# A change to a kernel

A Trainium2 kernel in Tile. Each change is traced through the code before it is run; then its result is given, and at the end why.

## The inputs

From the reference program:

~~~python
kernel_name = 'mk_gnn_preln_d1_gnn_r8_fca230'
_drawn_inputs = setup_inputs
def setup_inputs(seed: int=0):
    np.random.seed(seed)
    _w = jnp.asarray
    def _rec_inputs():
        import jax
        import jax.numpy as jnp
        _gk = jax.random.key(seed)
        x = -0.000202 + 1 * jax.random.normal(jax.random.fold_in(_gk, 1), (6250, 64), jnp.float32)
        _s = jax.random.randint(jax.random.fold_in(_gk, 2), (100000,), 0, 6250, jnp.int32)
        _d = jax.random.randint(jax.random.fold_in(_gk, 3), (100000,), 0, 6250, jnp.int32)
        _loop = jnp.arange(6250, dtype=jnp.int32)
        src = jnp.concatenate([_s, _d, _loop])
        dst = jnp.concatenate([_d, _s, _loop])
        _o = jnp.argsort(dst, stable=True)
        src = src[_o]
        dst = dst[_o]
        edge_attr_64 = -5.16925e-05 + 1.00005 * jax.random.normal(jax.random.fold_in(_gk, 11), (206250, 64), jnp.float32)
        return (x, src, dst, edge_attr_64)
    x, src, dst, edge_attr_64 = _rec_inputs()
    def _L0_gnn_setup():
        import jax, jax.numpy as jnp
        import numpy as np
        N_NODES = 12500
        N_EDGES = 200000
        D = 64
        key = jax.random.key(seed)
        ks = jax.random.split(key, 7)
        x = jax.random.normal(ks[0], (N_NODES, D), dtype=jnp.float32)
        edge_index = jax.random.randint(ks[1], (2, N_EDGES), 0, N_NODES, dtype=jnp.int64)
        edge_attr = jax.random.normal(ks[2], (N_EDGES, D), dtype=jnp.float32)
        s = 1.0 / np.sqrt(D)
        W1 = jax.random.normal(ks[3], (D, D), dtype=jnp.float32) * s
        b1 = jnp.zeros((D,), dtype=jnp.float32)
        W2 = jax.random.normal(ks[4], (D, D), dtype=jnp.float32) * s
        b2 = jnp.zeros((D,), dtype=jnp.float32)
        return {'x': x, 'edge_index': edge_index, 'edge_attr': edge_attr, 'W1': W1, 'b1': b1, 'W2': W2, 'b2': b2}
    _L0_gnn_all = _L0_gnn_setup()
    _L0_gnn_in = {k: v for k, v in _L0_gnn_all.items() if k in ('W1', 'b1', 'W2', 'b2')}
    del _L0_gnn_all
    return {'x': x, 'src': src, 'dst': dst, 'edge_attr_64': edge_attr_64, 'L0_gnn_W1': _L0_gnn_in['W1'], 'L0_gnn_b1': _L0_gnn_in['b1'], 'L0_gnn_W2': _L0_gnn_in['W2'], 'L0_gnn_b2': _L0_gnn_in['b2']}
def setup_inputs(seed=0):
    import zlib
    import numpy as np
    out = dict(_drawn_inputs(seed))
    spreads = {'L0_gnn_b1': (0.0, 0.8), 'L0_gnn_b2': (0.0, 0.8)}
    factors = {}
    for name, (base, spread) in spreads.items():
        noise = np.random.default_rng([zlib.crc32(name.encode()), seed]).standard_normal(out[name].shape)
        drawn = base * np.exp(spread * noise) if base else spread * noise
        out[name] = jnp.asarray(drawn.astype(out[name].dtype))
    for name, factor in factors.items():
        out[name] = (out[name] * factor).astype(out[name].dtype)
    return out
~~~

## The kernel

This version passes the check below.

~~~python
from contextlib import ExitStack
import concourse.bass as bass
import concourse.tile as tile
from concourse import mybir
from concourse.bass import ds
from concourse.masks import make_identity
from concourse._compat import with_exitstack
F32 = mybir.dt.float32
I32 = mybir.dt.int32
I16 = mybir.dt.int16
BF16 = mybir.dt.bfloat16
F16 = mybir.dt.float16
AF = mybir.ActivationFunctionType
ALU = mybir.AluOpType
AX = mybir.AxisListType
DVE = mybir.EngineType.DVE
N, E, D = 6250, 206250, 64
P = 128
G = 6
GE = P * G
NG = E // GE
TE = E - NG * GE
TP, TG = 71, 6
assert TP * TG == TE
TJ = 3
TD = TJ * P - (TE - P)
C = NG * G
CT = TJ + 1
CP = C + G
W = 32
WB = 512
R = 4
NB = N // (P * R)
TN = N - NB * P * R
EPS = 1e-5
LOOK = 12
AHEAD = 9
LAG = 2
AB = 4
RV = 16
H = 3
PP, RR = 112, 56
NP = PP * RR
assert (PP - 1) * RR < N <= NP
LASTR = N - (PP - 1) * RR
PARTS, BB = 28, 2
assert PARTS * BB == RR
S = 32
Q = PARTS * S // P
XC = 14
RAW = 5
F0 = RAW
KS = (NG + 1 - F0) // 2
assert F0 + 2 * KS == NG + 1
SETS = 3
assert KS % SETS == 0
NCH = KS // SETS
CC = SETS * 2 * H
ROUND = 1.5 * 2 ** 23
BIAS, STEP = 4096, 512
CHECKS = [NG // 4, NG // 2, 3 * NG // 4, NG - 6]
READY = [min(NG, -(-E * P * R * (c + 1) // (N * GE)) + 1) for c in range(NB)]
@with_exitstack
def kernel_body(
    ctx: ExitStack,
    tc: tile.TileContext,
    x: bass.AP,
    src_main: bass.AP,
    src_tail: bass.AP,
    dst_main: bass.AP,
    dst_tail: bass.AP,
    edge_attr: bass.AP,
    w1: bass.AP,
    b1: bass.AP,
    w2: bass.AP,
    b2: bass.AP,
    out: bass.AP,
):
    nc = tc.nc
    ctx.enter_context(tc.manual_schedule())
    const = ctx.enter_context(tc.tile_pool(name="const", bufs=1))
    edge = ctx.enter_context(tc.tile_pool(name="edge", bufs=LOOK))
    work = ctx.enter_context(tc.tile_pool(name="work", bufs=2))
    rank = ctx.enter_context(tc.tile_pool(name="rank", bufs=2))
    dram = ctx.enter_context(tc.tile_pool(name="dram", bufs=1, space=bass.MemoryType.DRAM))
    psum = ctx.enter_context(tc.tile_pool(name="psum", bufs=2, space=bass.MemoryType.PSUM))
    src_sb = const.tile([P, CP], I32, name="src_sb")
    dst_sb = const.tile([P, CP], I32, name="dst_sb")
    FIRST = (F0 + 2 * 2 * SETS) * G
    nc.sync.dma_start(out=src_sb[:, :FIRST], in_=src_main[:, :FIRST])
    ln_stack = ExitStack()
    lnp = ln_stack.enter_context(tc.tile_pool(name="ln", bufs=2))
    x_sb = lnp.tile([PP, RR, D], F32, name="x_sb", bufs=1)
    eps_sb = const.tile([P, 1], F32, name="eps_sb")
    nc.vector.memset(eps_sb, EPS)
    low = PP // 32 * 32
    nc.vector.memset(x_sb[low:PP, LASTR:].rearrange("p r d -> p (r d)"), 0.0)
    for r in range(0, RR, XC):
        nc.sync.dma_start(
            out=x_sb[:PP - 1, r:r + XC].rearrange("p r d -> p (r d)"),
            in_=x[:(PP - 1) * RR, :].rearrange("(p r) d -> p r d", r=RR)[:, r:r + XC].rearrange("p r d -> p (r d)"),
        )
        if r == 0:
            nc.sync.dma_start(out=x_sb[PP - 1:, :LASTR].rearrange("p r d -> p (r d)"),
                              in_=x[(PP - 1) * RR:, :].rearrange("(p r) d -> p (r d)", r=LASTR))
    nc.scalar.dma_start(out=src_sb[:, FIRST:C], in_=src_main[:, FIRST:])
    warm = const.tile([P, 1], F32, name="warm")
    nc.scalar.activation(warm, eps_sb, AF.Sqrt)
    def tail_load(t_sb, tail):
        flat = tail.rearrange("p j -> (p j)")
        nc.scalar.dma_start(out=t_sb[:, CP - CT:CP - 1], in_=flat[:TJ * P].rearrange("(p j) -> p j", j=TJ))
        nc.scalar.dma_start(out=t_sb[:, CP - 1:], in_=flat[TE - P:].rearrange("(p j) -> p j", j=1))
    nc.vector.memset(src_sb[:, C:CP - CT], 0.0)
    nc.vector.memset(dst_sb[:, C:CP - CT], 0.0)
    tail_load(src_sb, src_tail)
    nc.scalar.dma_start(out=dst_sb[:, :C], in_=dst_main)
    tail_load(dst_sb, dst_tail)
    w1_sb = const.tile([P, D], F32, name="w1_sb")
    w2_sb = const.tile([D, D], F32, name="w2_sb")
    b1_sb = const.tile([D, 1], F32, name="b1_sb")
    b2_sb = const.tile([P, D], F32, name="b2_sb")
    ident = lnp.tile([P, P], F32, name="ident", bufs=1)
    make_identity(nc, ident)
    slots = const.tile([P, WB], F32, name="slots")
    nc.gpsimd.iota(slots, pattern=[[1, WB]], base=1, channel_multiplier=0,
                   allow_small_or_imprecise_dtypes=True)
    ones = const.tile([P, P], F32, name="ones")
    nc.vector.memset(ones, 1.0)
    from0 = const.tile([P, S], F32, name="from0")
    nc.gpsimd.iota(from0, pattern=[[1, S]], base=0, channel_multiplier=0, allow_small_or_imprecise_dtypes=True)
    ident_b = const.tile([P, P], BF16, name="ident_b")
    nc.vector.tensor_copy(ident_b, ident)
    ones_b = const.tile([P, P], BF16, name="ones_b")
    nc.vector.memset(ones_b, 1.0)
    upper = const.tile([P, P], BF16, name="upper")
    nc.gpsimd.affine_select(out=upper, in_=ones_b, compare_op=ALU.is_gt, fill=0.0, base=0,
                            pattern=[[1, P]], channel_multiplier=-1)
    ids = const.tile([P, Q], F32, name="ids")
    for j in range(P // S):
        nc.gpsimd.iota(ids[j * S:(j + 1) * S], pattern=[[STEP * (P // S), Q]], base=BIAS + STEP * j,
                       channel_multiplier=1, allow_small_or_imprecise_dtypes=True)
    nodes_of = const.tile([P, BB], F32, name="nodes_of")
    nc.gpsimd.iota(nodes_of, pattern=[[PP, BB]], base=1, channel_multiplier=1, allow_small_or_imprecise_dtypes=True)
    hp = const.tile([PP, RR, 3, D], BF16, name="hp")
    h_rows = dram.tile([NP, D], F32, name="h_rows")
    z = const.tile([P, N + W], F32, name="z")
    nc.vector.memset(z[D:], 0.0)
    nc.vector.memset(z[:D, N:], 0.0)
    def attr_load(ea, g):
        if g < NG:
            nc.sync.dma_start(out=ea.rearrange("p j d -> p (j d)"),
                              in_=edge_attr[g * GE:(g + 1) * GE, :].rearrange("(p j) d -> p (j d)", j=G))
        else:
            nc.sync.dma_start(out=ea[:, G - CT:G - 1].rearrange("p j d -> p (j d)"),
                              in_=edge_attr[C * P:(C + TJ) * P, :].rearrange("(p j) d -> p (j d)", j=TJ))
            nc.sync.dma_start(out=ea[:, G - 1, :], in_=edge_attr[E - P:, :])
    def gather(xg, idx, n, rows):
        for j in range(n):
            nc.gpsimd.indirect_dma_start(
                out=xg[:, j, :], out_offset=None, in_=rows[:, :],
                in_offset=bass.IndirectOffsetOnAxis(ap=idx[:, j:j + 1], axis=0))
    def first_col(g):
        return 0 if g < NG else G - CT
    def pool_cols(g):
        return G - H if g >= F0 else G
    def load(g):
        ea = edge.tile([P, G, D], F32, name="ea")
        attr_load(ea, g)
        lo, hi = first_col(g), pool_cols(g)
        if g < RAW:
            xg = lnp.tile([P, G, D], F32, name="xr", bufs=RAW)
        else:
            xg = edge.tile([P, G - H, D], F32, name="xg")
        gather(xg[:, lo:], src_sb[:, g * G + lo:g * G + hi], hi - lo, x if g < RAW else h_rows)
        return ea, xg
    def cols_of(g):
        return slice(g * G + first_col(g), (g + 1) * G)
    loaded = [load(g) for g in range(RAW)]
    part = const.tile([P, NCH, CC], BF16, name="part")
    node = const.tile([P, NCH, CC], BF16, name="node")
    code = const.tile([P, NCH, CC], F32, name="code")
    of_part = const.tile([P, PARTS], F32, name="of_part")
    nc.vector.tensor_copy(of_part, from0[:, :PARTS])
    def of_sets(t_sb, c0, c1):
        g0, g1 = F0 + c0 * 2 * SETS, F0 + c1 * 2 * SETS
        return t_sb[:, g0 * G:g1 * G].rearrange("p (g j) -> p g j", j=G)[:, :, G - H:]
    def places(c0, c1):
        n = c1 - c0
        src = of_sets(src_sb, c0, c1)
        at = lambda t: t.rearrange("p c (g j) -> p (c g) j", j=H)
        row = lnp.tile([P, n, CC], F32, name="row", bufs=1)
        off = lnp.tile([P, n, CC], F32, name="off", bufs=1)
        second = lnp.tile([P, n, CC], F32, name="second", bufs=1)
        nc.vector.tensor_scalar(at(row), src, 1.0 / RR, 0.5 / RR - 0.5, op0=ALU.mult, op1=ALU.add)
        nc.vector.tensor_scalar(row, row, ROUND, ROUND - 1.0, op0=ALU.add, op1=ALU.subtract)
        nc.vector.scalar_tensor_tensor(at(off), at(row), float(-RR), src, op0=ALU.mult, op1=ALU.add)
        nc.vector.tensor_scalar(second, off, float(PARTS - RR), None, op0=ALU.is_ge)
        nc.vector.scalar_tensor_tensor(off, second, float(-PARTS), off, op0=ALU.mult, op1=ALU.add)
        nc.vector.scalar_tensor_tensor(node[:, c0:c1], second, float(PP), row, op0=ALU.mult, op1=ALU.add)
        nc.vector.tensor_scalar(part[:, c0:c1], off, float(RR), None, op0=ALU.add)
        nc.vector.tensor_scalar(code[:, c0:c1], off, float(STEP), float(BIAS + STEP * RR), op0=ALU.mult, op1=ALU.add)
    spot_rows = dram.tile([NCH * CC, P], BF16, name="spot_rows")
    ats, counts, marks, holds, ranks, spot_i = {}, {}, {}, {}, {}, {}
    def rank_at(c):
        ats[c] = rank.tile([P, CC, PARTS], BF16, name="at")
        nc.vector.tensor_tensor(ats[c], part[:, c].unsqueeze(2).to_broadcast([P, CC, PARTS]),
                                of_part.unsqueeze(1).to_broadcast([P, CC, PARTS]), ALU.is_equal)
    def rank_count(c):
        before = psum.tile([P, 2 * SETS, H, PARTS], F32, name="rows", bufs=2)
        at = ats[c].rearrange("p (g j) m -> p g j m", j=H)
        nc.tensor.matmul(before, upper, at, start=True, stop=False)
        for d in range(1, H):
            nc.tensor.matmul(before[:, :, d:], ones_b, at[:, :, :H - d], start=False, stop=(d == H - 1))
        counts[c] = before.rearrange("p g j m -> p (g j) m")
    def rank_of(c):
        mine = rank.tile([P, CC, PARTS], F16, name="mine", bufs=1)
        nc.vector.tensor_tensor(mine, counts.pop(c), ats[c], ALU.mult)
        ranks[c] = rank.tile([P, CC], F32, name="rank_of")
        nc.vector.tensor_reduce(ranks[c], mine, AX.X, ALU.add)
        spot_i[c] = rank.tile([P, CC], I16, name="spot_i")
        nc.vector.tensor_tensor(spot_i[c], ranks[c], code[:, c], ALU.add)
    def rank_marks(c):
        marks[c] = rank.tile([P, CC, PARTS], BF16, name="marks")
        nc.vector.tensor_tensor(marks[c], ats.pop(c), node[:, c].unsqueeze(2).to_broadcast([P, CC, PARTS]), ALU.mult)
    def rank_holds(c):
        holds[c] = rank.tile([P, CC, S], BF16, name="holds")
        nc.vector.tensor_tensor(holds[c], ranks[c].unsqueeze(2).to_broadcast([P, CC, S]),
                                from0.unsqueeze(1).to_broadcast([P, CC, S]), ALU.is_equal)
    def rank_fits(c):
        mine = of_sets(slot, c, c + 1)
        nc.vector.scalar_tensor_tensor(mine, ranks.pop(c).rearrange("p (g j) -> p g j", j=H), float(S), mine,
                                       op0=ALU.is_lt, op1=ALU.mult)
    def rank_turn(c):
        turned = psum.tile([CC, P], BF16, name="rows", bufs=2)
        nc.tensor.transpose(turned, spot_i.pop(c).bitcast(BF16), ident_b)
        sp = rank.tile([CC, P], BF16, name="sp")
        nc.scalar.copy(sp, turned)
        nc.sync.dma_start(out=spot_rows[c * CC:(c + 1) * CC, :], in_=sp)
    lines = {}
    def source(c):
        ps = psum.tile([PARTS, 2 * SETS, S], F32, name="rows", bufs=2)
        mk, oh = marks.pop(c), holds.pop(c)
        for i in range(2 * SETS):
            for t in range(H):
                nc.tensor.matmul(ps[:, i], mk[:, i * H + t, :], oh[:, i * H + t, :], start=(t == 0), stop=(t == H - 1))
        col = rank.tile([PARTS, 2 * SETS * S], I16, name="source")
        nc.scalar.copy(col, ps.rearrange("m i s -> m (i s)"))
        lines[c] = dram.tile([SETS, PARTS, 2 * S], I16, name="source_row", bufs=3)
        nc.sync.dma_start(out=lines[c].rearrange("k m s -> m k s"), in_=col.rearrange("m (k s) -> m k s", k=SETS))
    def ln_head(r):
        n = XC
        xv = x_sb[:, r:r + n]
        s = lnp.tile([PP, n], F32, name="ln_s")
        nc.vector.tensor_reduce(s, xv, AX.X, ALU.add)
        nc.vector.tensor_scalar_mul(s, s, 1.0 / D)
        nc.vector.tensor_tensor(xv, xv, s.unsqueeze(2).to_broadcast([PP, n, D]), ALU.subtract)
        sq = lnp.tile([PP, n, D], F32, name="ln_sq")
        nc.scalar.activation(sq, xv, AF.Square)
        return r, sq
    def ln_rows(r, sq):
        n = XC
        h = x_sb[:, r:r + n]
        v = lnp.tile([PP, n], F32, name="ln_v")
        nc.vector.tensor_reduce(v, sq, AX.X, ALU.add)
        nc.scalar.activation(v, v, AF.Sqrt, bias=eps_sb[:PP], scale=1.0 / D)
        nc.vector.reciprocal(v, v)
        nc.vector.scalar_tensor_tensor(h, h, 0.0, v.unsqueeze(2).to_broadcast([PP, n, D]),
                                       op0=ALU.max, op1=ALU.mult)
        nc.sync.dma_start(
            out=h_rows.rearrange("(p r) d -> p r d", r=RR)[:, r:r + n].rearrange("p r d -> p (r d)"),
            in_=h.rearrange("p r d -> p (r d)"),
        )
        return r, h
    def ln_turn(r, h):
        zv = z[:D, :NP].rearrange("d (p r) -> d p r", r=RR)
        for i in range(0, XC, 4):
            n = min(4, XC - i)
            pt = psum.tile([D, 4, PP], F32, name="rows", bufs=2)
            for u in range(n):
                nc.tensor.transpose(pt[:, u, :], h[:, i + u, :], ident[:PP, :PP])
            nc.scalar.copy(zv[:, :, r + i:r + i + n], pt[:, :n].rearrange("d u p -> d p u"))
    def ln_parts(r, h):
        hv = hp[:, r:r + XC]
        rest = lnp.tile([PP, XC, D], F32, name="rest")
        nc.scalar.copy(hv[:, :, 0], h)
        yield
        nc.vector.tensor_tensor(rest, h, hv[:, :, 0], ALU.subtract)
        nc.scalar.copy(hv[:, :, 1], rest)
        yield
        nc.vector.tensor_tensor(hv[:, :, 2], rest, hv[:, :, 1], ALU.subtract)
    def combine(xg, ea, n):
        nc.vector.tensor_tensor(xg[:, :n], xg[:, :n], ea[:, :n], ALU.add)
        msg = work.tile([P, G, D], F32, name="msg", bufs=3)
        nc.scalar.activation(msg[:, :n], xg[:, :n], AF.Relu)
        return msg
    left = const.tile([P, CP], I16, name="left")
    flag = const.tile([1, 1], I32, name="flag")
    most = const.tile([P, len(CHECKS)], F32, name="most")
    def find_left(i):
        lo = CHECKS[i - 1] * G if i else 0
        hi = CHECKS[i] * G if i + 1 < len(CHECKS) else CP
        lf, sl = left[:, lo:hi], slot[:, lo:hi]
        nc.vector.tensor_scalar(lf, sl, 1.0, None, op0=ALU.is_lt)
        nc.vector.scalar_tensor_tensor(lf, sl, float(W), lf, op0=ALU.is_gt, op1=ALU.add)
        nc.vector.scalar_tensor_tensor(lf, dst_sb[:, lo:hi], 1.0, lf, op0=ALU.add, op1=ALU.mult)
        if hi == CP:
            nc.vector.memset(left[:TD, CP - 1:], 0.0)
        nc.vector.tensor_reduce(most[:, i:i + 1], lf, AX.X, ALU.max)
        if hi < CP:
            return
        nc.vector.tensor_reduce(most[:, :1], most, AX.X, ALU.max)
        pf = psum.tile([P, R * D], F32, name="rows", bufs=2)
        nc.tensor.matmul(pf[0:1, 0:1], most[:, :1], ones[:, 0:1], start=True, stop=True)
        done = const.tile([1, NG + 1], F32, name="done")
        for c in range(-1, NB):
            to = READY[c + 1] + 1 if c + 1 < NB else NG + 1
            fr = READY[c] + 1 if c >= 0 else 0
            if fr < to:
                nc.vector.memset(done[:, fr:to], float(P * R * (c + 1)))
        nc.vector.tensor_tensor(done, base, done, ALU.is_lt)
        late = const.tile([1, 1], F32, name="late")
        nc.vector.tensor_reduce(late, done, AX.X, ALU.max)
        nc.vector.tensor_tensor(flag, late, pf[0:1, 0:1], ALU.add)
    starts = {}
    def window_start(g):
        if g % RV == 0:
            n = min(RV, NG + 1 - g)
            _, vals = nc.values_load_multi_w_load_instructions(
                dst_sb[0:1, g * G:(g + n - 1) * G + 1:G], engines=(DVE,), min_val=0, max_val=N - 1,
                skip_runtime_bounds_check_because="dst holds numbers of nodes")
            for k, v in enumerate(vals):
                starts[g + k] = v
        return starts.pop(g)
    backs, sources, spots, found, picked, halves, picks = {}, {}, {}, {}, {}, {}, {}
    def source_load(k):
        sources[k] = rank.tile([P, PARTS * 2 * S], I16, name="sources")
        nc.sync.dma_start(out=sources[k][:PP], in_=lines[k // SETS][k % SETS].rearrange("(o m) s -> o (m s)", o=1)
                          .to_broadcast([PP, PARTS * 2 * S]))
    def spot_load(k):
        spots[k] = rank.tile([P, 2 * H * P], BF16, name="spots")
        nc.sync.dma_start(out=spots[k], in_=spot_rows[k * 2 * H:(k + 1) * 2 * H, :]
                          .rearrange("(o t) s -> o (t s)", o=1).to_broadcast([P, 2 * H * P]))
    def find(k, b):
        if b == 0:
            found[k] = hot.tile([P, BB, PARTS, 2, S], BF16, name="found")
        nc.vector.tensor_scalar(found[k][:PP, b].rearrange("p m i s -> p (m i s)"), sources[k][:PP],
                                nodes_of[:PP, b:b + 1], None, op0=ALU.is_equal)
        if b == BB - 1:
            sources.pop(k)
    def back(k, q0, q1):
        if q0 == 0:
            backs[k] = hot.tile([P, Q, 2 * H, P], BF16, name="backs")
        for q in range(q0, q1):
            nc.vector.tensor_scalar(backs[k][:, q].rearrange("p t s -> p (t s)"), spots[k].bitcast(I16),
                                    ids[:, q:q + 1], None, op0=ALU.is_equal)
        if q1 == Q:
            spots.pop(k)
    J = P // S
    def slots_of(k, n0):
        ps = psum.tile([P, 2, 3 * D], F32, name="half", bufs=2)
        for u in range(2):
            i, q = divmod(n0 + u, Q)
            for b in range(BB):
                for j in range(J):
                    m = q * J + j
                    nc.tensor.matmul(ps[j * S:(j + 1) * S, u], found[k][:PP, b, m, i, :],
                                     hp[:, b * PARTS + m].rearrange("p t d -> p (t d)"),
                                     start=(b == 0), stop=(b == BB - 1))
        if n0 == 0:
            picked[k] = hot.tile([P, 2 * Q, 3 * D], BF16, name="picked")
        halves[k, n0] = ps
    def slots_out(k, n0):
        nc.scalar.copy(picked[k][:, n0:n0 + 2], halves.pop((k, n0)))
    def pick(g, cols):
        k, i = divmod(g - F0, 2)
        if cols[0] == 0:
            picks[g] = psum.tile([P, H, D], F32, name="pick", bufs=2)
        for u in cols:
            for q in range(Q):
                for t in range(3):
                    nc.tensor.matmul(picks[g][:, u], backs[k][:, q, i * H + u, :],
                                     picked[k][:, i * Q + q, t * D:(t + 1) * D],
                                     start=(q == 0 and t == 0), stop=(q == Q - 1 and t == 2))
    def norm_edges(xg):
        s = work.tile([P, G], F32, name="raw_s")
        nc.vector.tensor_reduce(s, xg, AX.X, ALU.add)
        nc.vector.tensor_scalar_mul(s, s, 1.0 / D)
        nc.vector.tensor_tensor(xg, xg, s.unsqueeze(2).to_broadcast([P, G, D]), ALU.subtract)
        sq = work.tile([P, G, D], F32, name="msg", bufs=3)
        nc.scalar.activation(sq, xg, AF.Square)
        fill()
        v = work.tile([P, G], F32, name="raw_v")
        nc.vector.tensor_reduce(v, sq, AX.X, ALU.add)
        nc.scalar.activation(v, v, AF.Sqrt, bias=eps_sb, scale=1.0 / D)
        fill()
        nc.vector.reciprocal(v, v)
        nc.vector.scalar_tensor_tensor(xg, xg, 0.0, v.unsqueeze(2).to_broadcast([P, G, D]),
                                       op0=ALU.max, op1=ALU.mult)
    aggs, hots, taken, msgs, banks = {}, {}, {}, {}, []
    def sum_into_z(g):
        at = window_start(g)
        nc.vector.tensor_tensor(z[:, ds(at, W)], z[:, ds(at, W)], aggs.pop(g), ALU.add)
    def one_hot(g):
        lo = first_col(g)
        n = G - lo
        oh = work.tile([P, G, W], F32, name="oh")
        nc.vector.tensor_tensor(
            oh[:, lo:], slot[:, cols_of(g)].unsqueeze(2).to_broadcast([P, n, W]),
            slots[:, :W].unsqueeze(1).to_broadcast([P, n, W]), ALU.is_equal)
        hots[g] = oh
    def enter(g):
        if g <= NG and g not in taken:
            taken[g] = loaded[g] if g < RAW else load(g)
    def messages(g):
        lo, m = first_col(g), pool_cols(g)
        ea, xg = taken.pop(g)
        if g < RAW:
            norm_edges(xg)
        nc.vector.tensor_tensor(ea[:, lo:m], ea[:, lo:m], xg[:, lo:m], ALU.add)
        if m < G:
            nc.vector.tensor_tensor(ea[:, m:], ea[:, m:], picks.pop(g), ALU.add)
        msg = work.tile([P, G, D], F32, name="msg", bufs=3)
        nc.scalar.activation(msg[:, lo:], ea[:, lo:], AF.Relu)
        msgs[g] = msg
    def window_sum(g):
        lo, oh, msg = first_col(g), hots.pop(g), msgs.pop(g)
        if g % AB == 0:
            banks.append(psum.tile([P, AB, W], F32, name="agg", bufs=2))
        pa = banks[-1][:, g % AB]
        for j in range(lo, G):
            i = (j - lo) % 2
            nc.tensor.matmul(pa[i * D:(i + 1) * D], msg[:, j, :], oh[:, j, :], start=(j < lo + 2), stop=(j >= G - 2))
        aggs[g] = pa
    xbs = {}
    def old_rows(c):
        n0 = c * P * R
        p, r = (P, R) if c < NB else (TN, 1)
        xb = work.tile([P, R, D], F32, name="xb")
        nc.sync.dma_start(out=xb[:p, :r].rearrange("p r d -> p (r d)"),
                          in_=x[n0:n0 + p * r, :].rearrange("(p r) d -> p (r d)", r=r))
        return xb
    def hidden(c):
        n0 = c * P * R
        p, r = (P, R) if c < NB else (TN, 1)
        p1 = psum.tile([D, P * R], F32, name="rows", bufs=2)
        nc.tensor.matmul(p1[:, :p * r], w1_sb, z[:, n0:n0 + p * r], start=True, stop=True)
        xb = xbs.pop(c) if c in xbs else old_rows(c)
        h1 = work.tile([D, R, P], F32, name="h1")
        nc.scalar.activation(h1[:, :r, :p], p1[:, :p * r].rearrange("d (p r) -> d r p", r=r), AF.Relu, bias=b1_sb)
        return h1, xb
    def result(c, h1, xb):
        n0 = c * P * R
        p, r = (P, R) if c < NB else (TN, 1)
        p2 = psum.tile([P, R * D], F32, name="rows", bufs=2)
        for k in range(r):
            nc.tensor.matmul(p2[:p, k * D:(k + 1) * D], h1[:, k, :p], w2_sb, start=True, stop=True)
        o = work.tile([P, R, D], F32, name="o")
        nc.scalar.copy(o[:p, :r].rearrange("p r d -> p (r d)"), p2[:p, :r * D])
        return o, xb
    def store(c, o, xb):
        n0 = c * P * R
        p, r = (P, R) if c < NB else (TN, 1)
        nc.vector.tensor_tensor(xb[:p, :r], xb[:p, :r], b2_sb[:p].unsqueeze(1).to_broadcast([p, r, D]), ALU.add)
        nc.vector.tensor_tensor(o[:p, :r], o[:p, :r], xb[:p, :r], ALU.add)
        nc.sync.dma_start(out=out[n0:n0 + p * r, :].rearrange("(p r) d -> p (r d)", r=r),
                          in_=o[:p, :r].rearrange("p r d -> p (r d)"))
    hid, res = {}, {}
    def blocks_behind(g):
        for c in sorted(res):
            store(c, *res.pop(c))
        for c in sorted(hid):
            res[c] = result(c, *hid.pop(c))
        for c in range(NB):
            if READY[c] == g:
                hid[c] = hidden(c)
    def chunk(i, then):
        if i % (2 * SETS) == 0 and 0 <= i // (2 * SETS) < NCH:
            then(i // (2 * SETS))
    def is_set(k):
        return 0 <= k < KS
    def half(g):
        k, i = divmod(g - F0, 2)
        first = ((0, 2), (8, 10))[i]
        later = ((4, 6), (12,))[i]
        now = is_set(k + 1)
        enter(g + AHEAD)
        if i == 0:
            if is_set(k + 3):
                source_load(k + 3)
        elif is_set(k + 3):
            spot_load(k + 3)
        if g >= 1:
            window_sum(g - 1)
        if now:
            for n0 in first:
                slots_of(k + 1, n0)
                slots_out(k + 1, n0)
        if g >= LAG:
            sum_into_z(g - LAG)
            blocks_behind(g - LAG)
        messages(g)
        if g < NG:
            pick(g + 1, (0, 1))
        if now:
            for n0 in later:
                slots_of(k + 1, n0)
                slots_out(k + 1, n0)
        if g < NG:
            pick(g + 1, (2,))
        one_hot(g)
        if i == 0:
            if is_set(k + 1):
                back(k + 1, 4, Q)
            if is_set(k + 2):
                find(k + 2, 0)
        else:
            if is_set(k + 2):
                back(k + 2, 0, 4)
                find(k + 2, 1)
        at = g - F0
        chunk(at + 14, rank_at)
        chunk(at + 13, rank_count)
        chunk(at + 12, rank_of)
        chunk(at + 11, rank_marks)
        chunk(at + 11, rank_turn)
        chunk(at + 10, rank_holds)
        chunk(at + 10, rank_fits)
        chunk(at + 9, source)
        if g in CHECKS:
            find_left(CHECKS.index(g))
    def fill():
        while split:
            if next(split[0], True) is None:
                return
            split.pop(0)
    slot = const.tile([P, CP], I16, name="slot")
    base = const.tile([1, NG + 1], F32, name="base")
    def slots_of_edges():
        nc.vector.tensor_copy(dst_sb[0:1, C:C + 1], dst_sb[0:1, CP - CT:CP - CT + 1])
        nc.vector.tensor_copy(base, dst_sb[0:1, 0:C + 1:G])
        pb = psum.tile([P, P * R], F32, name="rows", bufs=2)
        nc.tensor.matmul(pb[:, :NG + 1], ones[0:1, :], base, start=True, stop=True)
        nc.vector.scalar_tensor_tensor(
            slot[:, :C].rearrange("p (g j) -> p g j", j=G),
            dst_sb[:, :C].rearrange("p (g j) -> p g j", j=G), 1.0,
            pb[:, :NG].unsqueeze(2).to_broadcast([P, NG, G]), op0=ALU.add, op1=ALU.subtract)
        nc.vector.scalar_tensor_tensor(
            slot[:, CP - CT:], dst_sb[:, CP - CT:], 1.0,
            pb[:, NG:NG + 1].to_broadcast([P, CT]), op0=ALU.add, op1=ALU.subtract)
        nc.vector.memset(slot[:TD, CP - 1:], 0.0)
        nc.vector.memset(slot[:, C:CP - CT], 1.0)
    heads, rows = [], []
    places(0, 2)
    rank_at(0)
    rank_count(0)
    for r in range(0, RR, XC):
        heads.append(ln_head(r))
        if r == 0:
            rank_of(0)
            rank_marks(0)
            rank_holds(0)
        if len(heads) > 1:
            rows.append(ln_rows(*heads[-2]))
        if r == XC:
            rank_turn(0)
            source(0)
    rows.append(ln_rows(*heads[-1]))
    split = [ln_parts(*r) for r in rows]
    nc.sync.dma_start(out=w1_sb[:D], in_=w1)
    nc.sync.dma_start(out=w1_sb[D:], in_=w1)
    nc.sync.dma_start(out=w2_sb, in_=w2)
    nc.sync.dma_start(out=b1_sb, in_=b1.rearrange("(d o) -> d o", o=1))
    nc.sync.dma_start(out=b2_sb, in_=b2.rearrange("(o d) -> o d", o=1).to_broadcast([P, D]))
    slots_of_edges()
    for r in rows:
        ln_turn(*r)
    rank_fits(0)
    for g in range(AHEAD):
        enter(g)
    places(2, NCH)
    for k in (0, 1):
        source_load(k)
        spot_load(k)
    for g in range(RAW):
        enter(g + AHEAD)
        messages(g)
        one_hot(g)
        if g == 0:
            rank_at(1)
            rank_count(1)
        if g == 1:
            rank_of(1)
            rank_marks(1)
            rank_turn(1)
        if g == 2:
            rank_holds(1)
            rank_fits(1)
            source(1)
        if g == 3:
            rank_at(2)
            rank_count(2)
        if g >= 1:
            window_sum(g - 1)
        if g > LAG:
            sum_into_z(g - LAG - 1)
    sum_into_z(RAW - LAG - 1)
    while split:
        fill()
    ln_stack.close()
    hot = ctx.enter_context(tc.tile_pool(name="hot", bufs=2))
    find(0, 0)
    find(0, 1)
    back(0, 0, Q)
    for n0 in range(0, 2 * Q, 2):
        slots_of(0, n0)
        slots_out(0, n0)
    source_load(2)
    spot_load(2)
    pick(F0, (0, 1, 2))
    find(1, 0)
    find(1, 1)
    back(1, 0, 4)
    for g in range(F0, NG + 1):
        half(g)
    xbs[NB] = old_rows(NB)
    for c in sorted(hid):
        res[c] = result(c, *hid.pop(c))
    window_sum(NG)
    for c in sorted(res):
        store(c, *res.pop(c))
    for g in range(NG + 1 - LAG, NG + 1):
        sum_into_z(g)
    store(NB, *result(NB, *hidden(NB)))
    def all_windows(msg, lf, n):
        for w in range(0, N, WB):
            wn = min(WB, N - w)
            lw = work.tile([P, G], F32, name="lw")
            nc.vector.tensor_scalar(lw[:, :n], lf, float(w), None, op0=ALU.subtract)
            pw = psum.tile([D, WB], F32, name="rows", bufs=2)
            for j in range(n):
                ow = work.tile([P, WB], F32, name="ow")
                nc.vector.tensor_scalar(ow[:, :wn], slots[:, :wn], lw[:, j:j + 1], None, op0=ALU.is_equal)
                nc.tensor.matmul(pw[:, :wn], msg[:, j, :], ow[:, :wn], start=(j == 0), stop=(j == n - 1))
            nc.vector.tensor_tensor(z[:D, w:w + wn], z[:D, w:w + wn], pw[:, :wn], ALU.add)
    any_left = nc.values_load(flag[0:1, 0:1], min_val=0, max_val=P * N)
    with tc.If(any_left > 0):
        with tc.For_i(0, NG, 1) as i:
            idx = work.tile([P, G], I32, name="idx")
            lf = work.tile([P, G], F32, name="lf")
            nc.vector.tensor_copy(idx, src_sb[:, ds(i * G, G)])
            nc.vector.tensor_copy(lf, left[:, ds(i * G, G)])
            ea = edge.tile([P, G, D], F32, name="ea")
            nc.sync.dma_start(out=ea.rearrange("p j d -> p (j d)"),
                              in_=edge_attr[ds(i * GE, GE), :].rearrange("(p j) d -> p (j d)", j=G))
            xa = hot.tile([P, G, D], F32, name="xa")
            gather(xa, idx, G, h_rows)
            all_windows(combine(xa, ea, G), lf, G)
        ea = edge.tile([P, G, D], F32, name="ea")
        attr_load(ea, NG)
        xa = hot.tile([P, G, D], F32, name="xa")
        gather(xa[:, G - CT:], src_sb[:, CP - CT:], CT, h_rows)
        all_windows(combine(xa[:, G - CT:], ea[:, G - CT:], CT), left[:, CP - CT:], CT)
        for c in range(NB + 1):
            store(c, *result(c, *hidden(c)))
_OUTS = [((N, D), 'float32')]
def kernel(x, src, dst, edge_attr_64, L0_gnn_W1, L0_gnn_b1, L0_gnn_W2, L0_gnn_b2):
    import numpy as _np
    import concourse.bacc as _bacc
    import concourse.tile as _tile
    from concourse import mybir as _mybir
    from concourse.bass_utils import run_bass_kernel_spmd as _run
    def groups(a):
        a = _np.asarray(a)
        main = a[:NG * GE].reshape(NG, P, G).transpose(1, 0, 2).reshape(P, NG * G)
        return main, a[NG * GE:].reshape(TP, TG)
    src_main, src_tail = groups(src)
    dst_main, dst_tail = groups(dst)
    ins = {
        "x": x, "src_main": src_main, "src_tail": src_tail, "dst_main": dst_main, "dst_tail": dst_tail,
        "edge_attr": edge_attr_64, "w1": L0_gnn_W1, "b1": L0_gnn_b1, "w2": L0_gnn_W2, "b2": L0_gnn_b2,
    }
    nc = _bacc.Bacc("TRN2", target_bir_lowering=False, num_devices=1)
    arrays, args = {}, []
    for name, a in ins.items():
        a = _np.ascontiguousarray(a)
        arrays[f"in_{name}_dram"] = a
        args.append(nc.dram_tensor(f"in_{name}_dram", a.shape, _mybir.dt.from_np(a.dtype), kind="ExternalInput").ap())
    for i, (shape, dtype) in enumerate(_OUTS):
        dt = _mybir.dt.from_np(_np.dtype(dtype))
        args.append(nc.dram_tensor(f"out_{i}_dram", shape, dt, kind="ExternalOutput").ap())
    with _tile.TileContext(nc) as tc:
        kernel_body(tc, *args)
    r = _run(nc, [arrays], core_ids=[0])
    got = tuple(r.results[0][f"out_{i}_dram"] for i in range(len(_OUTS)))
    return got[0]
~~~

## The check

Each version is built for the chip and then run in the instruction-level simulator with its race detector on. The run must end, and the outputs must be finite and agree with the reference within bounds. A version can fail by a data race, a semaphore race, a deadlock, NaN or inf, wrong values, a read of memory that it has not written, or a refusal by the build. The simulator fills memory that was never written with NaN and refuses most reads of bytes that still belong to an earlier tile. Tile gives a tile its slot at its first write; tiles of one tag take their slots in the order in which the code first writes them, while other ready work may be reordered; a deadlock over slots is found when the kernel is built.

## Change 1, to the kernel above

~~~diff
--- before.py
+++ after.py
@@ -16,7 +16,7 @@
 DVE = mybir.EngineType.DVE
 N, E, D = 6250, 206250, 64
 P = 128
-G = 6
+G = 8
 GE = P * G
 NG = E // GE
 TE = E - NG * GE
@@ -27,16 +27,16 @@
 C = NG * G
 CT = TJ + 1
 CP = C + G
-W = 32
+W = 48
 WB = 512
 R = 4
 NB = N // (P * R)
 TN = N - NB * P * R
 EPS = 1e-5
-LOOK = 12
-AHEAD = 9
+LOOK = 9
+AHEAD = 6
 LAG = 2
-AB = 4
+AB = 8
 RV = 16
 H = 3
 PP, RR = 112, 56
@@ -48,7 +48,7 @@
 S = 32
 Q = PARTS * S // P
 XC = 14
-RAW = 5
+RAW = 4
 F0 = RAW
 KS = (NG + 1 - F0) // 2
 assert F0 + 2 * KS == NG + 1
@@ -373,14 +373,18 @@
         nc.scalar.copy(picked[k][:, n0:n0 + 2], halves.pop((k, n0)))
     def pick(g, cols):
         k, i = divmod(g - F0, 2)
-        if cols[0] == 0:
-            picks[g] = psum.tile([P, H, D], F32, name="pick", bufs=2)
+        ps, lo = picks[g][len(picks[g]) - 2 + (cols[0] > 0)]
         for u in cols:
             for q in range(Q):
-                for t in range(3):
-                    nc.tensor.matmul(picks[g][:, u], backs[k][:, q, i * H + u, :],
-                                     picked[k][:, i * Q + q, t * D:(t + 1) * D],
-                                     start=(q == 0 and t == 0), stop=(q == Q - 1 and t == 2))
+                nc.tensor.matmul(ps[:, u - lo, :3].rearrange("p t d -> p (t d)"), backs[k][:, q, i * H + u, :],
+                                 picked[k][:, i * Q + q], start=(q == 0), stop=(q == Q - 1))
+    def room(g):
+        ea, m = taken[g][0], G - H
+        picks[g] = []
+        for lo, n in ((0, 2), (2, 1)):
+            ps = psum.tile([P, 2, 4, D], F32, name="pick", bufs=3)
+            nc.scalar.copy(ps[:, :n, 3], ea[:, m + lo:m + lo + n])
+            picks[g].append((ps, lo))
     def norm_edges(xg):
         s = work.tile([P, G], F32, name="raw_s")
         nc.vector.tensor_reduce(s, xg, AX.X, ALU.add)
@@ -396,7 +400,8 @@
         nc.vector.reciprocal(v, v)
         nc.vector.scalar_tensor_tensor(xg, xg, 0.0, v.unsqueeze(2).to_broadcast([P, G, D]),
                                        op0=ALU.max, op1=ALU.mult)
-    aggs, hots, taken, msgs, banks = {}, {}, {}, {}, []
+    aggs, hots, taken, msgs = {}, {}, {}, {}
+    bank = psum.tile([P, AB, W], F32, name="agg", bufs=1)
     def sum_into_z(g):
         at = window_start(g)
         nc.vector.tensor_tensor(z[:, ds(at, W)], z[:, ds(at, W)], aggs.pop(g), ALU.add)
@@ -418,15 +423,14 @@
             norm_edges(xg)
         nc.vector.tensor_tensor(ea[:, lo:m], ea[:, lo:m], xg[:, lo:m], ALU.add)
         if m < G:
-            nc.vector.tensor_tensor(ea[:, m:], ea[:, m:], picks.pop(g), ALU.add)
+            for (ps, at), n in zip(picks.pop(g), (2, 1)):
+                nc.vector.tensor_reduce(ea[:, m + at:m + at + n], ps[:, :n].rearrange("p j t d -> p j d t"), AX.X, ALU.add)
         msg = work.tile([P, G, D], F32, name="msg", bufs=3)
         nc.scalar.activation(msg[:, lo:], ea[:, lo:], AF.Relu)
         msgs[g] = msg
     def window_sum(g):
         lo, oh, msg = first_col(g), hots.pop(g), msgs.pop(g)
-        if g % AB == 0:
-            banks.append(psum.tile([P, AB, W], F32, name="agg", bufs=2))
-        pa = banks[-1][:, g % AB]
+        pa = bank[:, g % AB]
         for j in range(lo, G):
             i = (j - lo) % 2
             nc.tensor.matmul(pa[i * D:(i + 1) * D], msg[:, j, :], oh[:, j, :], start=(j < lo + 2), stop=(j >= G - 2))
@@ -500,6 +504,7 @@
             blocks_behind(g - LAG)
         messages(g)
         if g < NG:
+            room(g + 1)
             pick(g + 1, (0, 1))
         if now:
             for n0 in later:
@@ -616,7 +621,9 @@
         slots_out(0, n0)
     source_load(2)
     spot_load(2)
-    pick(F0, (0, 1, 2))
+    room(F0)
+    pick(F0, (0, 1))
+    pick(F0, (2,))
     find(1, 0)
     find(1, 1)
     back(1, 0, 4)
~~~

### Trace

1. The hunks in order.
- `G = 8`: changes GE, NG, CP, KS, NCH, CHECKS, READY and the shapes of `src_sb`, `dst_sb`, `slot`, `left`, `ea`, `xg`, `xr`, `msg`, `oh`. The line `TP, TG = 71, 6` with its assert is outside the diff.
- `W = 48`, `LOOK = 9`, `AHEAD = 6`, `AB = 8`: window width (`z`, `oh`, "agg"), slots of pool `edge`, load distance, ring of window sums.
- `RAW = 4`: F0, slots of "xr", prologue trips.
- `pick`: no longer allocates; accumulates over q into `ps[:, u - lo, :3]`, 192 columns per matmul.
- New `room`: two PSUM tiles `[P, 2, 4, D]`, tag "pick", `bufs=3`; ScalarE copies `ea` into index 3.
- `bank`: one "agg" tile, `bufs=1`, made once.
- `messages`: `tensor_reduce` from PSUM into `ea`.
- `window_sum`: writes `bank[:, g % AB]`.
- `half` and the prologue: `room` before `pick`.

2. Constants. GE = 1024. 201 × 1024 = 205824, so NG = 201 and TE = 426. 71 × 6 = 426, so `assert TP * TG == TE` holds. With G = 6, 268 × 768 = 205824 too, so the tail is unchanged and TD = 384 − 298 = 86. C = 1608, C × P = 205824, CP = 1616. KS = (202 − 4) // 2 = 99 and 4 + 198 = 202 = NG + 1. 99 % 3 = 0, NCH = 33, CC = 18. All asserts hold.

3. Tail layout. CT = 4, so the tail columns are 1612..1615, `first_col(NG)` = 4 and `pool_cols` = 5. Group 201 gathers column 4 and picks columns 5..7. `xg` is `[P, 5, D]`, and `xg[:, 4:5]` is in range. `attr_load` writes `ea[:, 4:7]` and `ea[:, 7]`. `room(201)` reads `ea[:, 5:7]` and `ea[:, 7:8]`, both written. `nc.vector.memset(src_sb[:, C:CP - CT], 0.0)` covers 1608..1611. FIRST = 16 × 8 = 128, and `places(0, 2)` reads groups 4..15, columns below 128, which lie inside the first load.

4. PSUM banks. "rows" takes 2. "half" is 384 fp32 = 1536 bytes, 2 banks. "pick" is 2 × 4 × 64 × 4 = 2048 bytes, one bank × 3. "agg" is 8 × 48 × 4 = 1536 bytes, 1 bank. The total is 8, and PSUM has 8 banks per partition. It fits exactly. `pb[:, :202]` stays inside 512 columns.

5. SBUF per partition, against the passing version. `edge` was 12 × (1536 + 768) = 27648 and is now 9 × (2048 + 1280) = 29952, +2304. "msg" +1536. "oh" goes from 1536 to 3072, +1536. "xr" goes from 7680 to 8192, +512. "xa" +1024, in `hot`, which opens after `ln` closes. `part`, `node` and `code` shrink by 11 × 18 × 8 = 1584. `base` and `done` shrink by about 540. Net growth is about 4 to 5 KiB.
The total for the `hot` phase: const is about 12.9 (src, dst) + 25.2 (z) + 21.5 (hp) + 6.5 (slot, left) + 4.8 + about 7 = 78 KB. `edge` is 30 KB. `work` is about 6.1 + 3.1 + 2 + 4 + 2 + 4 = 21.5 KB. `rank` is about 2 + 1 + 2 + 2.3 + 7.2 + 3.1 + 1.5 = 19 KB. `hot` is 14.3 + 21.5 + 10.8 + 4.1 = 51 KB. The sum is about 200 KB against roughly 208 KiB = 213 KB, a margin above 5 KiB.

6. `pick` index. `picks[g]` has 2 entries, so the index is `(cols[0] > 0)`. Columns (0, 1) go to entry 0 with lo = 0. Column (2,) goes to entry 1 with lo = 2, and `u - lo` = 0. The output `ps[:, u, :3]` is 192 contiguous fp32 at word u × 256, inside one bank. The moving operand `picked[k][:, i*Q+q]` is `[128, 192]` bf16.

7. Does `start=True` destroy the ScalarE seed or the neighbour? The Trainium skill, PSUM — Partial Sum Buffer, states that the first matmul of a group clears the written-bits of the bank but not the data. The seed at words 192..255 and 448..511 is never a matmul output, so it stays. The u = 0 group ends at q = 6 before u = 1 starts, and matmuls complete in program order, so cleared bits meet no further accumulate. The write is fp32, which is legal for ScalarE into PSUM.

8. The reduce reads `ps[:, :n]` as `p j d t` and sums four words: three parts of h plus `ea`. For n = 1 only index 0 is read, written by `ps[:, :1, 3]` and by `pick(g, (2,))`. Index 1 of the second tile is never written and never read. The reduce has one PSUM input and runs on VectorE. It overwrites `ea[:, 5:8]`, which `room` read earlier, and Tile orders that pair. The result equals the old `ea + picks`.

9. Slots of "pick". `half(g)` runs `messages(g)`, which releases both tiles of g, before `room(g + 1)` writes two new ones. The first new tile takes the third slot. The second waits for the first reduce of `messages(g)`, which is earlier in the code. No cycle forms. `taken[g + 1]` exists: `enter` has covered groups up to 9 after the prologue, and `half(4)` enters 10.

10. Slots of `edge`. `enter(g + 6)` precedes `messages(g)`, so "ea" tiles g..g+6 are live, 7 of 9. In the prologue, `h_rows` is written before `enter(4)`, and groups 0..5 plus 6 at g = 0 give 7. "xr" holds 4 tiles in 4 slots.

11. The single "agg" bank. Can TensorE overwrite a slot before it is read, or collide with VectorE? `window_sum(g - 1)` writes slot (g−1) % 8 and `sum_into_z(g - 2)` then reads slot (g−2) % 8. A slot is reused 8 groups later, long after its read in code order. Both are in one tile and one bank, which Tile serializes between two engines. The two groups of a window use partitions 0..63 and 64..127, different quadrants, each started by `j < lo + 2`. The tail runs j = 4..7, two per half. Prologue: `sum_into_z(0)` at g = 3, `sum_into_z(1)` after the loop, `half(4)` sums group 2. None is skipped.

12. Rank schedule with F0 = 4. The prologue trips g = 0..3 still run the g == 3 work, `rank_at(2)` and `rank_count(2)`. `half(4)` has at = 0, so `rank_of(2)` runs with the "rows" tile of `rank_count(2)` held and one other slot free. No other "rows" allocation falls between them. `one_hot(g)` for chunk c first runs at at = 6c, after `rank_fits(c)` at 6c − 10.

13. Window and READY. There are 33 edges per node, so 1024 edges span about 31 nodes, well under 48. READY[0] = ceil(206250 × 512 / (6250 × 1024)) + 1 = 18, and READY[11] = 199, reached by `blocks_behind(199)` in `half(201)`. `hid[11]` is then finished by the code after the loop. CHECKS end at 195. `find_left(3)` at g = 195 reads `slot` from column 1200 to its end; the last `rank_fits(32)` ran at at = 182, g = 186. A late block or rank overflow sets `flag` and runs the fallback, whose shapes follow G. `z[:, ds(at, W)]` ends at most at 6249 + 48 < N + W.

14. No fault was found. The riskiest new access is the ScalarE seed sharing a bank with later `start=True` matmuls; it is closed by `ps[:, u - lo, :3]`, which keeps matmuls off index 3. Next are the full 8 banks and the single "agg" bank. The forecast is a pass.

Verdict before the run: it passes the check (chance of passing: 77 in 100).

### Result

The version passed the check. It also gave the right result on a Trainium2 chip.

## Why change 1 passed

A near version read memory that it had not written, or went out of bounds:

~~~text
RuntimeError: Attempt to read data for sbuf tensor msg_1026 (id: 129) accessed memory that's potentially conflicting with
  - msg_711 (line 393, id: 112)
~~~

From that version to this one:

~~~diff
--- before.py
+++ after.py
@@ -401,5 +401,6 @@
         nc.vector.scalar_tensor_tensor(xg, xg, 0.0, v.unsqueeze(2).to_broadcast([P, G, D]),
                                        op0=ALU.max, op1=ALU.mult)
-    aggs, hots, taken, msgs, banks = {}, {}, {}, {}, []
+    aggs, hots, taken, msgs = {}, {}, {}, {}
+    bank = psum.tile([P, AB, W], F32, name="agg", bufs=1)
     def sum_into_z(g):
         at = window_start(g)
@@ -423,6 +424,6 @@
         nc.vector.tensor_tensor(ea[:, lo:m], ea[:, lo:m], xg[:, lo:m], ALU.add)
         if m < G:
-            for (ps, lo), n in zip(picks.pop(g), (2, 1)):
-                nc.vector.tensor_reduce(ea[:, m + lo:m + lo + n], ps[:, :n].rearrange("p j t d -> p j d t"), AX.X, ALU.add)
+            for (ps, at), n in zip(picks.pop(g), (2, 1)):
+                nc.vector.tensor_reduce(ea[:, m + at:m + at + n], ps[:, :n].rearrange("p j t d -> p j d t"), AX.X, ALU.add)
         msg = work.tile([P, G, D], F32, name="msg", bufs=3)
         nc.scalar.activation(msg[:, lo:], ea[:, lo:], AF.Relu)
@@ -430,7 +431,5 @@
     def window_sum(g):
         lo, oh, msg = first_col(g), hots.pop(g), msgs.pop(g)
-        if g % AB == 0:
-            banks.append(psum.tile([P, AB, W], F32, name="agg", bufs=1))
-        pa = banks[-1][:, g % AB]
+        pa = bank[:, g % AB]
         for j in range(lo, G):
             i = (j - lo) % 2
~~~

The easiest place to break is the new loop in `messages`, which sits between two uses of `lo`. `lo, m = first_col(g), pool_cols(g)` gives 0 for every group below NG. After the loop, `nc.scalar.activation(msg[:, lo:], ea[:, lo:], AF.Relu)` must write every column that `window_sum` reads in `for j in range(lo, G)`, where `lo` is a fresh `first_col(g)`. The line `for (ps, at), n in zip(picks.pop(g), (2, 1))` leaves `lo` untouched, so the two ranges agree.

The near version wrote `for (ps, lo), n`. `room` appends the offsets 0 and 2, so `lo` left the loop as 2. From group 4, the first with `m < G`, only `msg[:, 2:]` was written, while the matmuls read `msg[:, 0, :]` and `msg[:, 1, :]`. Those bytes still belonged to an earlier tile of tag "msg". The message names such a pair, msg_1026 against msg_711; the line it gives is `sq = work.tile([P, G, D], F32, name="msg", bufs=3)` in `norm_edges`. The reader is likely `window_sum(4)`; the message names no instruction.

The rule comes from the code: a Python loop target rebinds the function's name. The message supplies the refusal of the stale read. On a chip the near version would likely have added stale values into `z` (not run). The original kernel had no loop there.

The trace in hindsight. The forecast was right. Steps 2, 4, 7 and 8 carried it: the asserts hold, 2 + 2 + 3 + 1 = 8 banks, and the matmuls stay off index 3 of `ps`. Step 8 used the right offsets for the reduce but never checked that `lo` survives the loop for `msg[:, lo:]`, the place where the near version broke; step 14 ranked other risks and omitted it. Step 5 rested on estimates ("about 7", "about 200 KB"); the build settles that SBUF and the eight banks fit. The correct chip result settles, for these inputs, the ScalarE seed beside `start=True` matmuls and the single "agg" bank.

To carry over. When a change adds a loop inside a kernel helper, compare its loop targets with the names used after the loop, above all slice bounds. Then check that the range written to the next tile still covers the range its reader computes on its own.
